# A change to a kernel

A Trainium2 kernel in raw Bass. Each change is traced through the code before it is run; then its result is given, and at the end why.

## The inputs

The reference program's inputs, by name, type and shape:

~~~text
x: float32 [8, 128, 128]
ctx_1024: float32 [8, 128, 128]
g_xattn: float32 [1]
g_ffn: float32 [1]
L0_xattn_Wq: float32 [128, 128]
L0_xattn_bq: float32 [128]
L0_xattn_Wk: float32 [128, 128]
L0_xattn_bk: float32 [128]
L0_xattn_Wv: float32 [128, 128]
L0_xattn_bv: float32 [128]
L0_xattn_Wo: float32 [128, 128]
L0_xattn_bo: float32 [128]
L0_ffn_gate_w: float32 [16, 128]
L0_ffn_gate_bias: float32 [16]
L0_ffn_w1: float32 [16, 96, 128]
L0_ffn_w2: float32 [16, 128, 96]
L0_ffn_w3: float32 [16, 96, 128]
L0_ffn_ws1: float32 [96, 128]
L0_ffn_ws2: float32 [128, 96]
L0_ffn_ws3: float32 [96, 128]
~~~

## The kernel

This version passes the check below. Parts that the changes do not touch are left out, as marked.

~~~python
from contextlib import ExitStack
import numpy as np
import concourse.bass as bass
from concourse import mybir
F32 = mybir.dt.float32
F32R = mybir.dt.float32r
I32 = mybir.dt.int32
BF16 = mybir.dt.bfloat16
ALU = mybir.AluOpType
ACT = mybir.ActivationFunctionType
AX_X = mybir.AxisListType.X
B, S, D = 8, 128, 128
H = 16
DK = D // H
NT = B * S
NHALF = 2
HB = B // NHALF
HT = NT // NHALF
QT = NT // 4
NQ = NT // QT
QB = QT // S
HP = H // 2
NE, NI, NG = 16, 96, 4
EG = NE // NG
TOP_G, TOP_E = 2, 4
SCALE = 2.5
EPS = 1e-5
PARTS = 3
MPARTS = 2
SLOTS = {"q": (0, 0, 0, 1, 1, 2), "k": (0, 1, 2, 0, 1, 0)}
NS = len(SLOTS["q"])
KROWS = NS * DK
MROWS = KROWS + MPARTS
NBLK = NE * NI // 128 + 1
SENT, MASKED, TAKEN = -3e38, -1e38, 3e38
def rows_of(k):
    return (NE * NI, NE * NI + NI) if k == 0 else ((k - 1) * 128, k * 128)
def flamingo(nc, x, k_pack, ctxT1, w_pack, vectors, w13T, w2T, out):
    with ExitStack() as stack:
        def sb(name, shape, dt=F32):
            return stack.enter_context(nc.sbuf_tensor(name, shape, dt))
        def sem(name):
            return stack.enter_context(nc.semaphore(name))
# ... lines 44 to 51 left out
        x2_sb = sb("x2_sb", [128, B, D])
# ... lines 53 to 57 left out
        tg = sb("tg", [128, 2])
# ... lines 59 to 61 left out
        w2hi, w2lo = sb("w2hi", [128, NBLK, D], F32R), sb("w2lo", [128, NBLK, D], F32R)
        identF, identB = sb("identF", [128, 128]), sb("identB", [128, 128], BF16)
        rest = sb("rest", [128, 2, QT])
        part = {"q": sb("qpart", [128, 2, NS, QT], BF16), "k": sb("kpart", [128, 2, NS, QT], BF16)}
        QS = [sb(f"QS{h}", [128, HP, 2, HT], BF16) for h in range(NHALF)]
        KS = [sb(f"KS{h}", [128, HP, HT], BF16) for h in range(NHALF)]
        v_pad = sb("v_pad", [128, B, H, 32])
        PT = sb("PT", [128, 2, H, S])
# ... lines 70 to 72 left out
        OA = sb("OA", [128, 4 * S])
# ... lines 74 to 79 left out
        nt = sb("nt", [128, 3, B])
        x2T = sb("x2T", [128, HT])
        x2hi = [sb(f"x2hi{h}", [128, HT], F32R) for h in range(NHALF)]
        x2lo = [sb(f"x2lo{h}", [128, HT], F32R) for h in range(NHALF)]
        eneg = sb("eneg", [128, HB, NE])
        score = sb("score", [128, HB, NE])
# ... lines 86 to 98 left out
        combpart = sb("combpart", [128, HB, PARTS, NE], BF16)
        combT = [sb(f"combT{h}", [PARTS * NE, HT], BF16) for h in range(NHALF)]
        sel = sb("sel", [PARTS * NE, NE, NI], BF16)
        products = QS[0][:, :, :, :].bitcast(F32).rearrange("p a b c -> p (a b c)")\
            .rearrange("p (i q) -> p i q", q=HT)
        hact, silu = products[:, 0:HBUF, :], products[:, HBUF:HBUF + 2, :]
        su = KS[0][:, :, :].bitcast(F32).rearrange("p a b -> p (a b)")\
            .rearrange("p (i q) -> p i q", q=HT)
        hhi, hlo = sb("hhi", [128, HBUF, HT], F32R), sb("hlo", [128, HBUF, HT], F32R)
        yT = PT[:, 0, 0:HB, :].rearrange("p h q -> p (h q)")
        o_sb = xb_sb
        scr = {t: [nc.dram_tensor(f"scr_{t}{c}", [H * DK, NS * QT], BF16, kind="Internal").ap()
                   for c in range(NQ)] for t in "qk"}
        ps = stack.enter_context(nc.psum_tensor("ps", [128, 8, 512], F32))
# ... lines 113 to 130 left out
        s1_done, max_read = sem("s1_done"), sem("max_read")
        parts_done, mt_done, mt_copied = sem("parts_done"), sem("mt_done"), sem("mt_copied")
        m_in = [sem("m_in0"), sem("m_in1")]
        s2_done, exp_done, pv_done, oa_ready = (sem("s2_done"), sem("exp_done"), sem("pv_done"),
                                                sem("oa_ready"))
        ot_done, on_ready, onT_done, onT_ready = (sem("ot_done"), sem("on_ready"), sem("onT_done"),
                                                  sem("onT_ready"))
        wo_done, x2_done = sem("wo_done"), sem("x2_done")
        x2T_ps, x2T_copied, x2hi_ready, x2lo_ready = (sem("x2T_ps"), sem("x2T_copied"),
                                                      sem("x2hi_ready"), sem("x2lo_ready"))
        logit_done, eneg_ready, comb_ready = sem("logit_done"), sem("eneg_ready"), sem("comb_ready")
        combT_ps, combT_ready = sem("combT_ps"), sem("combT_ready")
        g_done, u_done, c_done = sem("g_done"), sem("u_done"), sem("c_done")
        silu_done, u_read, h_done = sem("silu_done"), sem("u_read"), sem("h_done")
        hhi_done, hlo_done, hy_done = sem("hhi_done"), sem("hlo_done"), sem("hy_done")
        yT_ready, y_ps, out_ready, out_sent = (sem("yT_ready"), sem("y_ps"), sem("out_ready"),
                                               sem("out_sent"))
        block = stack.enter_context(nc.Block())
        S1B, S2B, OB, TB, MB = (0, 6), 2, 4, 5, 7
        YB, TYB = (6, 7), 6
        GB, UB, CB = (0, 2), (1, 3), (4, 5)
        combT_bank = ps[0:PARTS * NE, MB, 0:HT // 2].bitcast(BF16)
        def mT_ps(b):
            return ps[0:2 * MPARTS * HP, TB if b < 3 else OB, S:S + S // 2].bitcast(BF16)
        def bank(n, cols=512):
            return ps[:, n, 0:cols]
        def set_stacks(eng, c):
            cols = slice(QT * (c % 2) // 2, QT * (c % 2) // 2 + QT // 2)
            eng.memset(KS[c // 2][:, :, :].bitcast(F32)[:, :, cols], ONES2).then_inc(stack_set[c], 1)
            eng.memset(QS[c // 2][:, :, :, :].bitcast(F32)[:, :, :, cols], 0.0)\
                .then_inc(stack_set[c], 1)
        def ctxT(first, n):
            if first < QT:
                return k_sb[:, D + 2 + first:D + 2 + first + n]
            return ctx1_sb[:, first - QT:first - QT + n]
        def tok(b):
            return b // HB, slice((b % HB) * S, (b % HB + 1) * S)
        def routed(s):
            return s - s // NBLK
        def wait_u_read(eng, s):
            if s >= 0 and s % NBLK:
                eng.wait_ge(u_read, routed(s))
            elif s >= 0:
                eng.wait_ge(h_done, s + 1)
        PROJ = [(t, c) for c in range(NQ) for t in "kq"]
        PROJ_BANK = {("k", 0): 0, ("q", 0): 1, ("k", 1): 4, ("q", 1): 5, ("k", 2): 3, ("q", 2): 4}
        MID, LOW = {"q": (3, 4), "k": (1, 4)}, {"q": 5, "k": 2}
        def proj_ps(t, c):
            cols = slice(QT * (c == 3), QT * (c == 3) + QT)
            return ps[:, PROJ_BANK[t, min(c, 2)], cols]
        def gather(eng, n):
            t, c = PROJ[n]
            cols = slice(QT * (c % 2), QT * (c % 2) + QT)
            eng.wait_ge(scr_out[t][c], 16)
            eng.wait_ge(stack_set[c], 2)
            for ph in range(2):
                src = scr[t][c][HP * DK * ph:HP * DK * (ph + 1), :]
                rows = slice(64 * ph, 64 * ph + KROWS)
                eng.dma_start(QS[c // 2][rows, :, ph, cols] if t == "q" else KS[c // 2][rows, :, cols],
                              src.rearrange("(h d) (s t) -> (d s) h t", d=DK, s=NS)
                              ).then_inc(stacked[t][c], 16)
        @block.sync
        def _(sp):
            sp.dma_start(x_sb[:, 0:QB, :], x[0:QB].rearrange("b s d -> s b d")).then_inc(x0_in, 16)
            sp.dma_start(k_sb[:, :], k_pack).then_inc(kp_in, 16)
            sp.dma_start(x_sb[:, QB:B, :], x[QB:B].rearrange("b s d -> s b d")).then_inc(x1_in, 16)
            sp.dma_start(ctx1_sb[:, :], ctxT1).then_inc(ctx1_in, 16)
            def spread(n):
                t, c = PROJ[n]
                if n < SPLIT_BY_DVE:
                    sp.wait_ge(slots_ready, n + 1)
                else:
                    sp.wait_ge(low_ready, n - SPLIT_BY_DVE + 1)
                sp.wait_ge(first_copied, n + 1)
                sp.dma_start(scr[t][c], part[t][:, c % 2, :, :].rearrange("p s t -> p (s t)"))\
                    .then_inc(scr_out[t][c], 16)
            spread(0)
            spread(1)
            gather(sp, 0)
            spread(2)
            gather(sp, 1)
            spread(3)
            gather(sp, 2)
            gather(sp, 3)
            spread(4)
            spread(5)
            for b in range(B):
                h, ts = tok(b)
                sp.wait_ge(mt_copied, b + 1)
                for ph in range(2):
                    n = MPARTS * HP
                    sp.dma_start(QS[h][64 * ph + KROWS:64 * ph + MROWS, :, ph, ts],
                                 mT_sb[n * ph:n * ph + n, b % 2, :]).then_inc(m_in[b % 2], 16)
                if b == 0:
                    spread(6)
                    spread(7)
            for h in range(NHALF):
                sp.wait_ge(out_ready, h + 1)
                sp.dma_start(out[HB * h:HB * h + HB].rearrange("b s d -> s b d"),
                             o_sb[:, HB * h:HB * h + HB, :]).then_inc(out_sent, 16)
            sp.wait_ge(out_sent, 16 * NHALF)
        @block.gpsimd
        def _(pool):
            steps = [0]
            def step(ins):
                steps[0] += 1
                ins.then_inc(pool_step, 1)
                pool.wait_ge(pool_step, steps[0])
            step(pool.memset(identF[:, :], 0.0))
            pool.affine_select(out=identF[:, :], in_=identF[:, :], compare_op=ALU.not_equal, fill=1.0,
                               base=0, pattern=[[-1, 128]], channel_multiplier=1).then_inc(ident_ready, 1)
            pool.wait_ge(ident_ready, 1)
            pool.tensor_copy(identB[:, :], identF[:, :]).then_inc(bident_ready, 1)
            set_stacks(pool, 1)
            step(pool.memset(v_pad[:, :, :, :], 0.0))
            pool.memset(v_pad[:, :, :, DK:DK + 1], 1.0).then_inc(vpad_ready, 1)
            pool.wait_ge(ln_ready, 1)
            for b in range(2 * QB, B):
                pool.tensor_scalar(xn_sb[:, b, :], x_sb[:, b, :], mv[:, b, 0:1], nt[:, 1, b:b + 1],
                                   ALU.subtract, ALU.mult).then_inc(xn_rest_ready, 1)
            for c in range(2, NQ):
                set_stacks(pool, c)
            for n in range(SPLIT_BY_DVE, len(PROJ)):
                t, c = PROJ[n]
                pool.wait_ge(mid_ready, n - SPLIT_BY_DVE + 1)
# ... lines 256 to 263 left out
            pool.wait_ge(tanh_ready, 1)
            step(pool.tensor_scalar(bo_sb, bo_sb, tg[:, 0:1], None, ALU.mult))
            pool.wait_ge(x0_in, 16)
            pool.wait_ge(x1_in, 16)
# ... lines 268 to 294 left out
            w2_sb = w_stage[:, :].rearrange("p (k n) -> p k n", n=D)
            pool.tensor_tensor(w2lo[0:NI, 0, :], w2_sb[0:NI, 0, :], w2hi[0:NI, 0, :].bitcast(F32),
                               ALU.subtract)
            pool.tensor_tensor(w2lo[:, 1:NBLK, :], w2_sb[:, 1:NBLK, :],
                               w2hi[:, 1:NBLK, :].bitcast(F32), ALU.subtract).then_inc(wsplit, 1)
            def low_x2(h):
                pool.wait_ge(x2T_copied, h + 1)
                pool.wait_ge(x2hi_ready, h + 1)
                pool.tensor_tensor(x2lo[h][:, :], x2T[:, :], x2hi[h][:, :].bitcast(F32),
                                   ALU.subtract).then_inc(x2lo_ready, 1)
            low_x2(0)
            for s in range(2 * NBLK - 2):
                r = rows_of(s % NBLK)
                n = r[1] - r[0]
                pool.wait_ge(hhi_done, s + 1)
                if s >= HBUF:
                    pool.wait_ge(hy_done, s + 1 - HBUF)
                pool.tensor_tensor(hlo[0:n, s % HBUF, :], hact[0:n, s % HBUF, :],
                                   hhi[0:n, s % HBUF, :].bitcast(F32), ALU.subtract).then_inc(hlo_done, 1)
                if s == X2T_AT - 1:
                    low_x2(1)
        @block.scalar
        def _(act):
# ... lines 318 to 320 left out
            def first_part(n):
                t, c = PROJ[n]
                act.wait_ge(kproj if t == "k" else qproj, min(c, 2) + 1)
                if c >= 2:
                    act.wait_ge(scr_out[t][c - 2], 16)
                if c == 3:
                    act.wait_ge(rest_ready, n - 1)
                act.activation(part[t][:, c % 2, 0, :], proj_ps(t, c), ACT.Identity,
                               bias=bk_sb if t == "k" else bq_sb).then_inc(proj_moved, 1)
            def copy_first_part(n):
                t, c = PROJ[n]
                to = slice(1, 3) if t == "q" else slice(3, 6, 2)
                act.wait_ge(proj_moved, n + 1)
                act.activation(part[t][:, c % 2, to, :],
                               part[t][:, c % 2, 0:1, :].broadcast_to([128, 2, QT]),
                               ACT.Copy).then_inc(first_copied, 1)
            def second_part(n):
                t, c = PROJ[n]
                one, other = MID[t]
                act.wait_ge(rest_ready, n + 1)
                act.activation(part[t][:, c % 2, one:other + 1:other - one, :],
                               rest[:, n % 2, :].unsqueeze(1).broadcast_to([128, 2, QT]),
                               ACT.Copy).then_inc(mid_ready, 1)
            def guess_rstd(n, cols):
                act.wait_ge(var_ready, n + 1)
                act.activation(lnv[:, cols], nt[:, 0, cols], ACT.Ln).then_inc(rstd_guess, 1)
                act.wait_ge(rstd_guess, 2 * n + 1)
                act.activation(rstd[:, cols], lnv[:, cols], ACT.Exp, scale=-0.5).then_inc(rstd_guess, 1)
            def move_xnT(n):
                cols = XN_COLS[n]
                act.wait_ge(xnT_ps, n + 1)
                act.activation(xnT[:, cols], bank(2 + n % 2, cols.stop - cols.start),
                               ACT.Copy).then_inc(xnT_ready, 1)
            guess_rstd(0, slice(0, QB))
            act.dma_start(w_stage[:, 0:NE * NI + NI], w13T[:, 0, :]).then_inc(w1_in, 16)
# ... lines 356 to 373 left out
            def high_weights(i, part_no):
                if i < 2:
                    act.wait_ge((w1_in, w3_in)[i], 16)
                    half = (NE * NI + NI) // 2
                    cols = slice(half * part_no, half * part_no + half)
                    ins = act.activation(w13hi[:, i, cols], w_stage[:, cols], ACT.Copy)
                elif part_no == 0:
                    act.wait_ge(w2_in, 32)
                    act.activation(w2hi[0:NI, 0, :], w_stage[0:NI, 0:D], ACT.Copy)
                    ins = act.activation(w2hi[:, 1:7, :].rearrange("p k n -> p (k n)"),
                                         w_stage[:, D:7 * D], ACT.Copy)
                else:
                    ins = act.activation(w2hi[:, 7:NBLK, :].rearrange("p k n -> p (k n)"),
                                         w_stage[:, 7 * D:NBLK * D], ACT.Copy)
                ins.then_inc(whi_ready, 1)
            def move_maxima(b):
                act.wait_ge(mt_done, b + 1)
                if b >= 2:
                    act.wait_ge(m_in[b % 2], 32 * (b // 2))
                act.activation(mT_sb[:, b % 2, :], mT_ps(b), ACT.Copy).then_inc(mt_copied, 1)
            def exponentials(b, c):
                act.wait_ge(s2_done, 2 * b + c + 1)
                if b >= 2 and c == 0:
                    act.wait_ge(pv_done, b - 1)
                act.activation(PT[:, b % 2, :, :].rearrange("k (p h) q -> k h p q", p=2)
                               [:, 4 * c:4 * c + 4, :, :],
                               ps[:, S2B:S2B + 2, :].rearrange("k n (h p q) -> k n h p q", h=2, p=2)
                               .rearrange("k n h p q -> k (n h) p q"), ACT.Exp, scale=DK ** -0.5).then_inc(exp_done, 1)
            def move_values(b):
                act.wait_ge(pv_done, b + 1)
                if b:
                    act.wait_ge(ot_done, b)
                act.activation(OA[:, :], bank(OB), ACT.Copy).then_inc(oa_ready, 1)
            def move_onT(b):
                act.wait_ge(onT_done, b + 1)
                act.wait_ge(mt_done, min(b + 4, B))
                if b:
                    act.wait_ge(wo_done, b)
                act.activation(onT[:, :], bank(OB, S), ACT.Copy).then_inc(onT_ready, 1)
            def move_x2T(h):
                act.wait_ge(x2T_ps, h + 1)
                if h:
                    act.wait_ge(x2lo_ready, h)
                    act.wait_ge(logit_done, h)
                act.activation(x2T[:, :], bank(MB), ACT.Copy).then_inc(x2T_copied, 1)
                act.activation(x2hi[h][:, :], bank(MB), ACT.Copy).then_inc(x2hi_ready, 1)
            def sigmoid_exp(h):
                act.wait_ge(logit_done, h + 1)
                act.activation(eneg[:, :, :], ps[:, MB, 0:HB * NE].rearrange("p (t e) -> p t e", e=NE),
                               ACT.Exp, scale=-1.0).then_inc(eneg_ready, 1)
            def move_combT(h):
                act.wait_ge(combT_ps, h + 1)
                act.activation(combT[h][:, :], combT_bank, ACT.Copy).then_inc(combT_ready, 1)
            def silus(s):
                r = rows_of(s % NBLK)
                n = r[1] - r[0]
                act.wait_ge(g_done, s + 1)
                wait_u_read(act, s - 2)
                act.activation(silu[0:n, s % 2, :], ps[0:n, GB[s % 2], :],
                               ACT.Silu).then_inc(silu_done, 1)
            def high_h(s):
                r = rows_of(s % NBLK)
                n = r[1] - r[0]
                act.wait_ge(h_done, s + 1)
                if s >= HBUF:
                    act.wait_ge(hy_done, s + 1 - HBUF)
                act.activation(hhi[0:n, s % HBUF, :], hact[0:n, s % HBUF, :], ACT.Copy).then_inc(hhi_done, 1)
            def move_yT(h):
                act.wait_ge(hy_done, NBLK * (h + 1))
                if h:
                    act.wait_ge(y_ps, h)
                act.activation(yT[:, :], bank(YB[h]), ACT.Copy).then_inc(yT_ready, 1)
            for i in range(B):
                if i >= 4:
                    move_onT(i - 4)
                if i:
                    move_maxima(i - 1)
                if i == 1:
                    second_part(6)
                    second_part(7)
                    act.wait_ge(vec_in, 16)
                    act.activation(tg[:, :], gates, ACT.Tanh).then_inc(tanh_ready, 1)
                    act.preload_act_table_set("natural_log_exp_and_others")
                    high_weights(0, 0)
                    high_weights(0, 1)
                if i >= 2:
                    exponentials(i - 2, 0)
# ... lines 461 to 469 left out
                if i == 2:
                    for n in range(4, len(PROJ)):
                        gather(act, n)
            move_onT(B - 4)
            move_maxima(B - 1)
            exponentials(B - 2, 0)
            guess_rstd(2, slice(0, HB))
            move_values(B - 3)
            exponentials(B - 2, 1)
# ... lines 479 to 487 left out
            move_onT(B - 1)
            silus(1)
            high_h(0)
            for s in range(2, EARLY):
                silus(s)
                if s == EARLY - 2:
                    move_combT(0)
            for s in range(EARLY, 2 * NBLK):
                if s == EARLY:
                    for early in range(1, EARLY - 2):
                        high_h(early)
                silus(s)
                if s == X2T_AT:
                    move_x2T(1)
                high_h(s - 2)
                if s == LOGITS_AT:
                    sigmoid_exp(1)
                if s == COMBT_AT:
                    move_combT(1)
                if s == NBLK + DOWN_LAG + 1:
                    move_yT(0)
            high_h(2 * NBLK - 2)
            high_h(2 * NBLK - 1)
            move_yT(1)
        @block.vector
        def _(dve):
            steps = [0]
            def step(ins):
                steps[0] += 1
                ins.then_inc(dve_step, 1)
                dve.wait_ge(dve_step, steps[0])
            def mark(ins):
                steps[0] += 1
                ins.then_inc(dve_step, 1)
            set_stacks(dve, 0)
            def ln_stats(src, b):
                return dve.bn_stats(stats[:, b, :], src[:, b, :])
            def ln_variance(cols):
                for b in range(cols.start, cols.stop):
                    ins = dve.bn_aggr(mv[:, b, :], stats[:, b, :])
                step(ins)
                dve.tensor_scalar(nt[:, 0, cols], mv[:, cols, 1], EPS, None, ALU.add).then_inc(var_ready, 1)
            def newton_step(to, r, cols):
                step(dve.tensor_tensor(nt[:, 2, cols], r, r, ALU.mult))
                step(dve.scalar_tensor_tensor(nt[:, 2, cols], nt[:, 2, cols], -0.5, nt[:, 0, cols],
                                              ALU.mult, ALU.mult))
                step(dve.scalar_tensor_tensor(to, nt[:, 2, cols], 1.5, r, ALU.add, ALU.mult))
            def ln_refine(n, cols, for_pool=None):
                dve.wait_ge(rstd_guess, 2 * n + 2)
                newton_step(nt[:, 1, cols], rstd[:, cols], cols)
                if for_pool:
                    dve.tensor_copy(nt[:, 2, cols], nt[:, 1, cols]).then_inc(for_pool, 1)
            def ln_apply(src, cols):
                for b in range(cols.start, cols.stop):
                    dve.tensor_scalar(xn_sb[:, b, :], src[:, b, :], mv[:, b, 0:1], nt[:, 1, b:b + 1],
                                      ALU.subtract, ALU.mult).then_inc(xn_ready, 1)
# ... lines 544 to 560 left out
            def move_v(n):
                dve.wait_ge(vproj, n + 1)
                dve.tensor_tensor(
                    v_pad[:, HB * n:HB * n + HB, :, 0:DK],
                    bank((TB, OB)[n]).rearrange("p (b h d) -> p b h d", b=HB, d=DK),
                    bv_sb.rearrange("p (h d) -> p h d", d=DK).unsqueeze(1)
                    .broadcast_to([128, HB, H, DK]), ALU.add).then_inc(v_ready, 1)
            lo4, hi4 = slice(0, HB), slice(HB, B)
            def ln_all_stats(cols):
                for b in range(cols.start, cols.stop):
                    ins = ln_stats(x_sb, b)
                step(ins)
                ln_variance(cols)
            dve.wait_ge(x0_in, 16)
            ln_all_stats(slice(0, QB))
            ln_refine(0, slice(0, QB))
            ln_apply(x_sb, slice(0, QB))
            dve.wait_ge(x1_in, 16)
# ... lines 579 to 587 left out
            def maxima(b, c):
                dve.wait_ge(s1_done, 2 * b + c + 1)
                if b and c == 0:
                    dve.wait_ge(parts_done, b)
                dve.tensor_reduce(negmax[:, :, 4 * c:4 * c + 4],
                                  ps[:, S1B[c]:S1B[c] + 2, :].rearrange("q p (h k) -> q p h k", k=S),
                                  AX_X, ALU.max, negate=True).then_inc(max_read, 1)
            def maxima_parts(b):
                dve.wait_ge(max_read, 2 * b + 2)
                if b:
                    dve.wait_ge(mt_done, b)
                mark(dve.tensor_copy(maxpart[:, :, 0, :], negmax[:, :, :]))
                if b >= 4:
                    dve.wait_ge(x2_done, b - 3)
                    mark(ln_stats(x2_sb, b - 4))
                dve.wait_ge(dve_step, steps[0] - (b >= 4))
                dve.tensor_tensor(maxpart[:, :, 1, :], negmax[:, :, :], maxpart[:, :, 0, :],
                                  ALU.subtract).then_inc(parts_done, 1)
            def normalize(b):
                o = bank(TB).rearrange("q (h r) -> q h r", r=32)
                dve.wait_ge(ot_done, b + 1)
                if b:
                    dve.wait_ge(on_ready, b)
                step(dve.reciprocal(rden[:, :], o[:, :, DK]))
                if b:
                    dve.wait_ge(onT_done, b)
                dve.tensor_tensor(on_sb[:, :, :], o[:, :, 0:DK],
                                  rden[:, :].unsqueeze(2).broadcast_to([128, H, DK]),
                                  ALU.mult).then_inc(on_ready, 1)
            def residual(b):
                dve.wait_ge(wo_done, b + 1)
                if b == 0:
                    dve.wait_ge(xb_ready, 1)
                dve.scalar_tensor_tensor(x2_sb[:, b, :], bank(TB, D), tg[:, 0:1], xb_sb[:, b, :],
                                         ALU.mult, ALU.add).then_inc(x2_done, 1)
            def route_scores(h):
                dve.wait_ge(eneg_ready, h + 1)
                step(dve.tensor_scalar(eneg[:, :, :], eneg[:, :, :], 1.0, None, ALU.add))
                step(dve.reciprocal(score[:, :, :], eneg[:, :, :]))
                step(dve.tensor_tensor(biased[:, :, :], score[:, :, :],
                                       gb_sb.unsqueeze(1).broadcast_to([128, HB, NE]), ALU.add))
                by_group = biased[:, :, :].rearrange("p t (g e) -> p (t g) e", e=EG)
                dve.tensor_tensor(pairs[:, 0, :, :], by_group[:, :, 0:2], by_group[:, :, 2:4], ALU.max)
                step(dve.tensor_tensor(pairs[:, 1, :, :], by_group[:, :, 0:2], by_group[:, :, 2:4],
                                       ALU.min))
                dve.tensor_tensor(gtop[:, 0, :], pairs[:, 0, :, 0], pairs[:, 0, :, 1], ALU.max)
                dve.tensor_tensor(gtop[:, 1, :], pairs[:, 0, :, 0], pairs[:, 0, :, 1], ALU.min)
                step(dve.tensor_tensor(gtop[:, 2, :], pairs[:, 1, :, 0], pairs[:, 1, :, 1], ALU.max))
                step(dve.tensor_tensor(gtop[:, 3, :], gtop[:, 1, :], gtop[:, 2, :], ALU.max))
                step(dve.tensor_tensor(gtop[:, 4, :], gtop[:, 0, :], gtop[:, 3, :], ALU.add))
            def route_groups():
                gs = gtop[:, 4, :].rearrange("p (t g) -> p t g", g=NG)
                other = gs.unsqueeze(2).broadcast_to([128, HB, NG, NG])
                own = gs.unsqueeze(3).broadcast_to([128, HB, NG, NG])
                dve.tensor_tensor(gcmp[:, 0, :, :, :], other, own, ALU.is_gt)
                step(dve.tensor_tensor(gcmp[:, 1, :, :, :], other, own, ALU.is_equal))
                step(dve.tensor_tensor(gcmp[:, 1, :, :, :], gcmp[:, 1, :, :, :], tri[:, :, :, :], ALU.mult))
                step(dve.tensor_tensor(gcmp[:, 0, :, :, :], gcmp[:, 0, :, :, :], gcmp[:, 1, :, :, :],
                                       ALU.add))
                step(dve.tensor_reduce(gpen[:, 0, :],
                                       gcmp[:, 0, :, :, :].rearrange("p t g o -> p (t g) o"),
                                       AX_X, ALU.add))
                step(dve.tensor_scalar(gpen[:, 1, :], gpen[:, 0, :], TOP_G - 0.5, MASKED,
                                       ALU.is_ge, ALU.mult))
                step(dve.tensor_tensor(
                    masked[:, :, 0:NE].rearrange("p t (g e) -> p t g e", e=EG),
                    biased[:, :, :].rearrange("p t (g e) -> p t g e", e=EG),
                    gpen[:, 1, :].rearrange("p (t g) -> p t g", g=NG).unsqueeze(3)
                    .broadcast_to([128, HB, NG, EG]), ALU.add))
            def route_top():
                for t in range(HB):
                    ins = dve.max(top8[:, t, :], masked[:, t, :])
                step(ins)
                step(dve.memset(top8[:, :, TOP_E:8], SENT))
                for t in range(HB):
                    ins = dve.match_replace(taken[:, t, :], top8[:, t, :], masked[:, t, :], TAKEN)
                step(ins)
            def route_sums():
                step(dve.scalar_tensor_tensor(wsel[:, :, :], taken[:, :, 0:NE], TAKEN / 2,
                                              score[:, :, :], ALU.is_ge, ALU.mult))
                step(dve.tensor_reduce(wsum[:, 0, :], wsel[:, :, :], AX_X, ALU.add))
            def route_weights():
                step(dve.tensor_scalar(wsum[:, 1, :], wsum[:, 0, :], 1e-20, None, ALU.add))
                step(dve.reciprocal(wsum[:, 2, :], wsum[:, 1, :]))
                step(dve.scalar_tensor_tensor(comb[:, :, :], wsel[:, :, :], SCALE,
                                              wsum[:, 2, :].unsqueeze(2).broadcast_to([128, HB, NE]),
                                              ALU.mult, ALU.mult))
            def route_parts(h):
                if h:
                    dve.wait_ge(combT_ps, h)
                step(dve.tensor_copy(combpart[:, :, 0, :], comb[:, :, :]))
                step(dve.tensor_tensor(combrest[:, :, :], comb[:, :, :], combpart[:, :, 0, :],
                                       ALU.subtract))
                step(dve.tensor_copy(combpart[:, :, 1, :], combrest[:, :, :]))
                dve.tensor_tensor(combpart[:, :, 2, :], combrest[:, :, :], combpart[:, :, 1, :],
                                  ALU.subtract).then_inc(comb_ready, 1)
            def times_u(s):
                if s % NBLK:
                    dve.wait_ge(silu_done, s + 1)
                    dve.wait_ge(u_done, s + 1)
                    if s >= 4:
                        dve.wait_ge(h_done, s - 3)
                    dve.tensor_tensor(su[:, s % 4, :], silu[:, s % 2, :], ps[:, UB[s % 2], :],
                                      ALU.mult).then_inc(u_read, 1)
            def times_weight(s):
                if s >= HBUF:
                    dve.wait_ge(hlo_done, s + 1 - HBUF)
                    dve.wait_ge(hhi_done, s + 1 - HBUF)
                if s % NBLK == 0:
                    dve.wait_ge(silu_done, s + 1)
                    dve.wait_ge(u_done, s + 1)
                    dve.tensor_tensor(hact[0:NI, s % HBUF, :], silu[0:NI, s % 2, :],
                                      ps[0:NI, UB[s % 2], :], ALU.mult).then_inc(h_done, 1)
                else:
                    dve.wait_ge(u_read, routed(s))
                    dve.wait_ge(c_done, routed(s))
                    dve.tensor_tensor(hact[:, s % HBUF, :], su[:, s % 4, :], ps[:, CB[s % 2], :],
                                      ALU.mult).then_inc(h_done, 1)
            def finish(h):
                dve.wait_ge(y_ps, h + 1)
                dve.scalar_tensor_tensor(o_sb[:, HB * h:HB * h + HB, :].rearrange("p b d -> p (b d)"),
                                         bank(TYB), tg[:, 1:2],
                                         x2_sb[:, HB * h:HB * h + HB, :].rearrange("p b d -> p (b d)"),
                                         ALU.mult, ALU.add).then_inc(out_ready, 1)
            for i in range(B):
                if i >= 4:
                    normalize(i - 4)
                maxima(i, 0)
                maxima(i, 1)
                if i >= 4:
                    residual(i - 4)
                maxima_parts(i)
                if i == HB + 3:
                    dve.wait_ge(dve_step, steps[0])
                    ln_variance(lo4)
                if i == 2:
                    move_v(1)
                if i == 0:
# ... lines 726 to 733 left out
            ln_refine(2, lo4)
            dve.wait_ge(xnT_ps, len(XN_COLS))
            ln_apply(x2_sb, lo4)
            normalize(B - 3)
            residual(B - 3)
            dve.wait_ge(consts, 2)
            route_scores(0)
            normalize(B - 2)
            route_groups()
            residual(B - 2)
            route_top()
            normalize(B - 1)
            times_weight(0)
            times_u(1)
            route_sums()
# ... lines 749 to 754 left out
            for b in range(HB, B):
                mark(ln_stats(x2_sb, b))
            times_weight(1)
            dve.wait_ge(dve_step, steps[0])
            ln_variance(hi4)
            root = (nt[:, 1, hi4], rstd[:, hi4])
            dve.wait_ge(var_ready, 4)
            mark(dve.tensor_scalar(root[1].bitcast(I32), nt[:, 0, hi4].bitcast(I32),
                                   -0.5, RSQRT_BITS, ALU.mult, ALU.add))
            for s in range(EARLY - 1, 2 * NBLK):
                times_u(s)
                if s == EARLY - 1:
                    times_weight(s - 2)
                if s != NBLK + 1:
                    times_weight(s - 1)
                if s == NBLK:
                    times_weight(s)
                if s == EARLY:
                    dve.wait_ge(dve_step, steps[0])
                    newton_step(root[0], root[1], hi4)
                    newton_step(root[1], root[0], hi4)
                    newton_step(root[0], root[1], hi4)
                if s == EARLY + 1:
                    ln_apply(x2_sb, hi4)
                if s == LOGITS_AT:
                    route_scores(1)
                if s == LOGITS_AT + 1:
                    route_groups()
                if s == LOGITS_AT + 2:
                    route_top()
                if s == LOGITS_AT + 3:
                    route_sums()
                    route_weights()
                if s == LOGITS_AT + 4:
                    route_parts(1)
                if s == NBLK + DOWN_LAG + 3:
                    finish(0)
            times_weight(2 * NBLK - 1)
            for s in range(2 * NBLK - 2, 2 * NBLK):
                dve.wait_ge(hhi_done, s + 1)
                dve.wait_ge(hlo_done, s)
                dve.wait_ge(hy_done, s + 1 - HBUF)
                dve.tensor_tensor(hlo[:, s % HBUF, :], hact[:, s % HBUF, :],
                                  hhi[:, s % HBUF, :].bitcast(F32), ALU.subtract).then_inc(hlo_done, 1)
            finish(1)
        @block.tensor
        def _(pe):
            def matmul(o, lhsT, rhs, start=True, stop=True):
                return pe.matmul(o, lhsT, rhs, start=start, stop=stop)
            def project_v(n):
                pe.wait_ge(rest_ready, (4, len(PROJ))[n])
                for b in range(HB * n, HB * n + HB):
                    ins = matmul(ps[:, (TB, OB)[n], (b % HB) * D:(b % HB + 1) * D], ctxT(b * S, S), wv_sb)
                ins.then_inc(vproj, 1)
            def transpose_xn(n):
                cols = XN_COLS[n]
                if n == 2:
                    pe.wait_ge(xnT_ready, 1)
                for b in range(cols.start // S, cols.stop // S):
                    if b < 2 * QB:
                        pe.wait_ge(xn_ready, b + 1)
                    else:
                        pe.wait_ge(xn_rest_ready, b - 2 * QB + 1)
                    at = b * S - cols.start
                    ins = pe.transpose(ps[:, 2 + n % 2, at:at + S], xn_sb[:, b, :], identF[:, :])
                ins.then_inc(xnT_ps, 1)
            def project_k(n):
                cols = XN_COLS[n]
                if n == 1:
                    pe.wait_ge(ctx1_in, 16)
                if n == 2:
                    pe.wait_ge(xnT_ready, 2)
                matmul(bank(PROJ_BANK["k", n], cols.stop - cols.start), wk_sb,
                       ctxT(cols.start, cols.stop - cols.start)).then_inc(kproj, 1)
            def project_q(n):
                cols = XN_COLS[n]
                pe.wait_ge(xnT_ready, n + 1)
                if n == 2:
                    pe.wait_ge(rest_ready, 3)
                matmul(bank(PROJ_BANK["q", n], cols.stop - cols.start), wq_sb,
                       xnT[:, cols]).then_inc(qproj, 1)
            pe.wait_ge(kp_in, 16)
# ... lines 837 to 846 left out
            def scores(b, c):
                n = 2 * b + c
                h, ts = tok(b)
                if c == 0 and b % QB == 0:
                    pe.wait_ge(stacked["k"][b // QB], 32)
                    pe.wait_ge(stacked["q"][b // QB], 32)
                if n >= 2:
                    pe.wait_ge(max_read, n - 1)
                for i in range(4):
                    for ph in range(2):
                        hp = 4 * c + i
                        ins = matmul(ps[:, S1B[c] + ph, i * S:(i + 1) * S], QS[h][:, hp, ph, ts],
                                     KS[h][:, hp, ts])
                ins.then_inc(s1_done, 1)
# ... lines 861 to 874 left out
            def transpose_maxima(b):
                pe.wait_ge(parts_done, b + 1)
                if b == 0:
                    pe.wait_ge(bident_ready, 1)
                    pe.wait_ge(v_ready, 1)
                else:
                    pe.wait_ge(mt_copied, b)
                if b >= 3:
                    pe.wait_ge(oa_ready, b - 2)
                pe.transpose(mT_ps(b), maxpart[:, :, :, :].rearrange("q p r h -> q (p r h)"),
                             identB[:, :]).then_inc(mt_done, 1)
# ... lines 886 to 898 left out
            def transpose_values(b):
                pe.wait_ge(oa_ready, b + 1)
                if b:
                    pe.wait_ge(x2_done, b)
                else:
                    pe.wait_ge(mt_copied, 3)
                for g in range(4):
                    ins = pe.transpose(ps[:, TB, g * S:(g + 1) * S], OA[:, g * S:(g + 1) * S],
                                       identF[:, :])
                ins.then_inc(ot_done, 1)
            def transpose_normalized(b):
                pe.wait_ge(on_ready, b + 1)
                pe.transpose(bank(OB, S), on_sb[:, :, :].rearrange("q h d -> q (h d)"),
                             identF[:, :]).then_inc(onT_done, 1)
            def project_out(b):
                pe.wait_ge(onT_ready, b + 1)
                pe.wait_ge(on_ready, b + 1)
                matmul(bank(TB, D), onT[:, :], wo_sb).then_inc(wo_done, 1)
            def transpose_x2(h):
                if h:
                    pe.wait_ge(combT_ready, h)
                else:
                    pe.wait_ge(max_read, 2 * B)
                for b in range(HB * h, HB * h + HB):
                    pe.wait_ge(xn_ready, 2 * QB + b + 1)
                    ins = pe.transpose(ps[:, MB, (b % HB) * S:(b % HB + 1) * S], xn_sb[:, b, :],
                                       identF[:, :])
                ins.then_inc(x2T_ps, 1)
            def logits(h):
                pe.wait_ge(x2T_copied, h + 1)
                pe.wait_ge(x2hi_ready, h + 1)
                for t in range(HB):
                    ins = matmul(ps[:, MB, t * NE:(t + 1) * NE], x2T[:, t * S:(t + 1) * S], gw_sb)
                ins.then_inc(logit_done, 1)
            def transpose_comb(h):
                pe.wait_ge(comb_ready, h + 1)
                for t in range(HB):
                    ins = pe.transpose(combT_bank[:, t * S:(t + 1) * S],
                                       combpart[:, t, :, :].rearrange("p r e -> p (r e)"), identB[:, :])
                ins.then_inc(combT_ps, 1)
            def split_product(o, whi, wlo, hi, lo, start=True, stop=True):
                matmul(o, whi, hi, start=start, stop=False)
                matmul(o, whi, lo, start=False, stop=False)
                return matmul(o, wlo, hi, start=False, stop=stop)
            def up_g(s):
                h, k = divmod(s, NBLK)
                r = rows_of(k)
                n = r[1] - r[0]
                cols = slice(*r)
                if k == 0:
                    pe.wait_ge(x2lo_ready, h + 1)
# ... lines 950 to 954 left out
                if s >= 2:
                    pe.wait_ge(silu_done, s - 1)
                split_product(ps[0:n, GB[s % 2], :], w13hi[:, 0, cols], w13lo[:, 0, cols],
                              x2hi[h][:, :], x2lo[h][:, :]).then_inc(g_done, 1)
            def up_u(s):
                h, k = divmod(s, NBLK)
                r = rows_of(k)
                n = r[1] - r[0]
                cols = slice(*r)
                wait_u_read(pe, s - 2)
                split_product(ps[0:n, UB[s % 2], :], w13hi[:, 1, cols], w13lo[:, 1, cols],
                              x2hi[h][:, :], x2lo[h][:, :]).then_inc(u_done, 1)
            def up(s):
                up_g(s)
                up_u(s)
            def weights(s):
                h, k = divmod(s, NBLK)
                cols = slice(*rows_of(k))
                if k:
                    if k == 1:
                        pe.wait_ge(combT_ready, h + 1)
                    if s == 1:
                        pe.wait_ge(sel_ready, 1)
                    if s == 1:
                        pe.wait_ge(x2_done, B)
                    if s == 2:
                        pe.wait_ge(onT_ready, B)
                    if s >= 2:
                        pe.wait_ge(h_done, s - 1)
                    matmul(ps[:, CB[s % 2], :], sel[:, :, :].rearrange("p e i -> p (e i)")[:, cols],
                           combT[h][:, :]).then_inc(c_done, 1)
            def down(s):
                h, k = divmod(s, NBLK)
                r = rows_of(k)
                n = r[1] - r[0]
                pe.wait_ge(hhi_done, s + 1)
                pe.wait_ge(hlo_done, s + 1)
                if s == 0:
                    pe.wait_ge(wsplit, 3)
                if s == NBLK:
                    pe.wait_ge(combT_ready, NHALF)
                split_product(bank(YB[h]), w2hi[0:n, k, :], w2lo[0:n, k, :], hhi[0:n, s % HBUF, :],
                              hlo[0:n, s % HBUF, :], start=(k == 0), stop=(k == NBLK - 1)).then_inc(hy_done, 1)
            def transpose_y(h):
                pe.wait_ge(yT_ready, h + 1)
                if h:
                    pe.wait_ge(out_ready, h)
                for t in range(HB):
                    ins = pe.transpose(ps[:, TYB, t * D:(t + 1) * D], yT[:, t * S:(t + 1) * S],
                                       identF[:, :])
                ins.then_inc(y_ps, 1)
            scores(0, 0)
            for i in range(B):
                if i and i < 4:
                    transpose_maxima(i - 1)
                scores(i, 1)
                if i >= 4:
                    transpose_normalized(i - 4)
                    transpose_maxima(i - 1)
                if i == 0:
                    project_q(2)
                    project_v(0)
                if i >= 2:
                    scores_less_max(i - 2, 0)
                if i == 2:
# ... lines 1020 to 1063 left out
            for s in range(EARLY, 2 * NBLK + DOWN_LAG):
                if s < 2 * NBLK:
                    up_g(s)
                    if s == X2T_AT:
                        transpose_x2(1)
                    if s == LOGITS_AT:
                        logits(1)
                    if s == COMBT_AT:
                        transpose_comb(1)
                    up_u(s)
                if s <= EARLY + 1:
                    weights(s - 2)
                elif s < 2 * NBLK:
                    weights(s - 1)
                if s == 2 * NBLK - 1:
                    weights(s)
                if s > EARLY:
                    down(s - DOWN_LAG - (s == EARLY + 1))
                if s == EARLY + 1:
                    weights(s - 1)
                    down(s - DOWN_LAG)
                if s == NBLK + DOWN_LAG + 2:
                    transpose_y(0)
            transpose_y(1)
ONES2 = float(np.array([0x3F803F80], np.uint32).view(np.float32)[0])
RSQRT_BITS = float(0x5F3759DF)
XN_COLS = (slice(0, QT), slice(QT, 2 * QT), slice(2 * QT, NT))
SPLIT_BY_DVE = 4
DOWN_LAG = 4
HBUF = 4
X2T_AT, LOGITS_AT, COMBT_AT = 8, 9, 15
EARLY = 5
def kernel(x, ctx_1024, g_xattn, g_ffn, L0_xattn_Wq, L0_xattn_bq, L0_xattn_Wk, L0_xattn_bk,
           L0_xattn_Wv, L0_xattn_bv, L0_xattn_Wo, L0_xattn_bo, L0_ffn_gate_w, L0_ffn_gate_bias,
           L0_ffn_w1, L0_ffn_w2, L0_ffn_w3, L0_ffn_ws1, L0_ffn_ws2, L0_ffn_ws3):
    import concourse.bacc as bacc
    from concourse.bass_utils import run_bass_kernel_spmd
    def column(a):
        return np.asarray(a).reshape(D, 1)
    def side_by_side(*arrays):
        return np.ascontiguousarray(np.concatenate([np.asarray(a) for a in arrays], -1))
    def features_first(w, shared):
        return np.concatenate([np.asarray(w).reshape(NE * NI, D), np.asarray(shared)], 0).T
    ctxT = np.asarray(ctx_1024).reshape(NT, D).T
# ... lines 1108 to 1119 left out
    }
    nc = bacc.Bacc("TRN2", target_bir_lowering=False, num_devices=1)
    args = [nc.dram_tensor(f"in_{n}", a.shape, mybir.dt.from_np(a.dtype), kind="ExternalInput").ap()
            for n, a in arrays.items()]
    out = nc.dram_tensor("out", (B, S, D), F32, kind="ExternalOutput").ap()
# ... lines 1125 to 1128 left out
~~~

## The check

Each version is built for the chip and then run in the instruction-level simulator with its race detector on. The run must end, and the outputs must be finite and agree with the reference within bounds. A version can fail by a data race, a semaphore race, a deadlock, NaN or inf, wrong values, a read of memory that it has not written, or a refusal by the build. The simulator fills memory that was never written with NaN and refuses most reads of bytes that still belong to an earlier tile.

## Change 1, to the kernel above

~~~diff
--- before.py
+++ after.py
@@ -143,11 +143,11 @@
         g_done, u_done, c_done = sem("g_done"), sem("u_done"), sem("c_done")
         silu_done, u_read, h_done = sem("silu_done"), sem("u_read"), sem("h_done")
         hhi_done, hlo_done, hy_done = sem("hhi_done"), sem("hlo_done"), sem("hy_done")
-        yT_ready, y_ps, out_ready, out_sent = (sem("yT_ready"), sem("y_ps"), sem("out_ready"),
-                                               sem("out_sent"))
+        yT_ready, yT_rest_ready, y_ps, out_ready, out_sent = (
+            sem("yT_ready"), sem("yT_rest_ready"), sem("y_ps"), sem("out_ready"), sem("out_sent"))
         block = stack.enter_context(nc.Block())
         S1B, S2B, OB, TB, MB = (0, 6), 2, 4, 5, 7
-        YB, TYB = (6, 7), 6
+        YB, TYB = (6, 7), (6, 6, 7)
         GB, UB, CB = (0, 2), (1, 3), (4, 5)
         combT_bank = ps[0:PARTS * NE, MB, 0:HT // 2].bitcast(BF16)
         def mT_ps(b):
@@ -189,6 +189,10 @@
                 eng.dma_start(QS[c // 2][rows, :, ph, cols] if t == "q" else KS[c // 2][rows, :, cols],
                               src.rearrange("(h d) (s t) -> (d s) h t", d=DK, s=NS)
                               ).then_inc(stacked[t][c], 16)
+        def send_out(eng, n):
+            batches = slice(OUT_BATCHES[n].start, OUT_BATCHES[n].stop)
+            eng.dma_start(out[batches].rearrange("b s d -> s b d"),
+                          o_sb[:, batches, :]).then_inc(out_sent, 16)
         @block.sync
         def _(sp):
             sp.dma_start(x_sb[:, 0:QB, :], x[0:QB].rearrange("b s d -> s b d")).then_inc(x0_in, 16)
@@ -224,11 +228,10 @@
                 if b == 0:
                     spread(6)
                     spread(7)
-            for h in range(NHALF):
-                sp.wait_ge(out_ready, h + 1)
-                sp.dma_start(out[HB * h:HB * h + HB].rearrange("b s d -> s b d"),
-                             o_sb[:, HB * h:HB * h + HB, :]).then_inc(out_sent, 16)
-            sp.wait_ge(out_sent, 16 * NHALF)
+            for n in range(2):
+                sp.wait_ge(out_ready, n + 1)
+                send_out(sp, n)
+            sp.wait_ge(out_sent, 16 * len(OUT_BATCHES))
         @block.gpsimd
         def _(pool):
             steps = [0]
@@ -440,9 +443,10 @@
                 act.activation(hhi[0:n, s % HBUF, :], hact[0:n, s % HBUF, :], ACT.Copy).then_inc(hhi_done, 1)
             def move_yT(h):
                 act.wait_ge(hy_done, NBLK * (h + 1))
+                n = (HT, HT // 2)[h]
                 if h:
                     act.wait_ge(y_ps, h)
-                act.activation(yT[:, :], bank(YB[h]), ACT.Copy).then_inc(yT_ready, 1)
+                act.activation(yT[:, 0:n], bank(YB[h], n), ACT.Copy).then_inc(yT_ready, 1)
             for i in range(B):
                 if i >= 4:
                     move_onT(i - 4)
@@ -509,6 +513,8 @@
             high_h(2 * NBLK - 2)
             high_h(2 * NBLK - 1)
             move_yT(1)
+            act.wait_ge(out_ready, 3)
+            send_out(act, 2)
         @block.vector
         def _(dve):
             steps = [0]
@@ -703,11 +709,12 @@
                     dve.wait_ge(c_done, routed(s))
                     dve.tensor_tensor(hact[:, s % HBUF, :], su[:, s % 4, :], ps[:, CB[s % 2], :],
                                       ALU.mult).then_inc(h_done, 1)
-            def finish(h):
-                dve.wait_ge(y_ps, h + 1)
-                dve.scalar_tensor_tensor(o_sb[:, HB * h:HB * h + HB, :].rearrange("p b d -> p (b d)"),
-                                         bank(TYB), tg[:, 1:2],
-                                         x2_sb[:, HB * h:HB * h + HB, :].rearrange("p b d -> p (b d)"),
+            def finish(n):
+                batches = slice(OUT_BATCHES[n].start, OUT_BATCHES[n].stop)
+                dve.wait_ge(y_ps, n + 1)
+                dve.scalar_tensor_tensor(o_sb[:, batches, :].rearrange("p b d -> p (b d)"),
+                                         bank(TYB[n], len(OUT_BATCHES[n]) * D), tg[:, 1:2],
+                                         x2_sb[:, batches, :].rearrange("p b d -> p (b d)"),
                                          ALU.mult, ALU.add).then_inc(out_ready, 1)
             for i in range(B):
                 if i >= 4:
@@ -767,8 +774,6 @@
                     times_weight(s - 2)
                 if s != NBLK + 1:
                     times_weight(s - 1)
-                if s == NBLK:
-                    times_weight(s)
                 if s == EARLY:
                     dve.wait_ge(dve_step, steps[0])
                     newton_step(root[0], root[1], hi4)
@@ -787,6 +792,8 @@
                     route_weights()
                 if s == LOGITS_AT + 4:
                     route_parts(1)
+                if s == NBLK:
+                    times_weight(s)
                 if s == NBLK + DOWN_LAG + 3:
                     finish(0)
             times_weight(2 * NBLK - 1)
@@ -796,7 +803,10 @@
                 dve.wait_ge(hy_done, s + 1 - HBUF)
                 dve.tensor_tensor(hlo[:, s % HBUF, :], hact[:, s % HBUF, :],
                                   hhi[:, s % HBUF, :].bitcast(F32), ALU.subtract).then_inc(hlo_done, 1)
+            dve.wait_ge(hy_done, NHALF * NBLK)
+            dve.tensor_copy(yT[:, HT // 2:HT], ps[:, YB[1], HT // 2:HT]).then_inc(yT_rest_ready, 1)
             finish(1)
+            finish(2)
         @block.tensor
         def _(pe):
             def matmul(o, lhsT, rhs, start=True, stop=True):
@@ -987,21 +997,20 @@
                 h, k = divmod(s, NBLK)
                 r = rows_of(k)
                 n = r[1] - r[0]
-                pe.wait_ge(hhi_done, s + 1)
-                pe.wait_ge(hlo_done, s + 1)
                 if s == 0:
                     pe.wait_ge(wsplit, 3)
                 if s == NBLK:
                     pe.wait_ge(combT_ready, NHALF)
-                split_product(bank(YB[h]), w2hi[0:n, k, :], w2lo[0:n, k, :], hhi[0:n, s % HBUF, :],
-                              hlo[0:n, s % HBUF, :], start=(k == 0), stop=(k == NBLK - 1)).then_inc(hy_done, 1)
-            def transpose_y(h):
-                pe.wait_ge(yT_ready, h + 1)
-                if h:
-                    pe.wait_ge(out_ready, h)
-                for t in range(HB):
-                    ins = pe.transpose(ps[:, TYB, t * D:(t + 1) * D], yT[:, t * S:(t + 1) * S],
-                                       identF[:, :])
+                pe.wait_ge(hhi_done, s + 1)
+                matmul(bank(YB[h]), w2hi[0:n, k, :], hhi[0:n, s % HBUF, :], start=(k == 0), stop=False)
+                matmul(bank(YB[h]), w2lo[0:n, k, :], hhi[0:n, s % HBUF, :], start=False, stop=False)
+                pe.wait_ge(hlo_done, s + 1)
+                matmul(bank(YB[h]), w2hi[0:n, k, :], hlo[0:n, s % HBUF, :], start=False,
+                       stop=(k == NBLK - 1)).then_inc(hy_done, 1)
+            def transpose_y(n):
+                for t, b in enumerate(OUT_BATCHES[n]):
+                    ins = pe.transpose(ps[:, TYB[n], t * D:(t + 1) * D],
+                                       yT[:, (b % HB) * S:(b % HB + 1) * S], identF[:, :])
                 ins.then_inc(y_ps, 1)
             scores(0, 0)
             for i in range(B):
@@ -1083,12 +1092,18 @@
                     weights(s - 1)
                     down(s - DOWN_LAG)
                 if s == NBLK + DOWN_LAG + 2:
+                    pe.wait_ge(yT_ready, 1)
                     transpose_y(0)
+            pe.wait_ge(yT_ready, 2)
+            pe.wait_ge(out_ready, 1)
             transpose_y(1)
+            pe.wait_ge(yT_rest_ready, 1)
+            transpose_y(2)
 ONES2 = float(np.array([0x3F803F80], np.uint32).view(np.float32)[0])
 RSQRT_BITS = float(0x5F3759DF)
 XN_COLS = (slice(0, QT), slice(QT, 2 * QT), slice(2 * QT, NT))
 SPLIT_BY_DVE = 4
+OUT_BATCHES = (range(0, HB), range(HB, HB + QB), range(HB + QB, B))
 DOWN_LAG = 4
 HBUF = 4
 X2T_AT, LOGITS_AT, COMBT_AT = 8, 9, 15
~~~

### Trace

**Step 1. The diff, hunk by hunk.**
- Semaphores: `yT_rest_ready` is added. `TYB` becomes (6, 6, 7), and `YB` stays (6, 7).
- `send_out(eng, n)` is new: it moves `o_sb[:, batches, :]` to `out` and adds 16 to `out_sent`.
- SP now sends pieces 0 and 1 and waits for `out_sent` 48.
- `move_yT(h)`: ACT copies 512 columns for h=0 and only 256 for h=1, from bank 6 or 7.
- ACT tail: waits for `out_ready` 3, then sends piece 2.
- `finish(n)`: three pieces of 512, 256 and 256 columns from banks 6, 6 and 7.
- DVE: `times_weight(13)` moves behind the routing calls of the same trip.
- DVE tail: `tensor_copy` of bank 7 columns 256:512 into `yT[:, 256:512]`, then `finish(1)` and `finish(2)`.
- `down(s)`: product order becomes whi·hhi, wlo·hhi, whi·hlo, with the `hlo_done` wait before the third.
- `transpose_y(n)`: its waits move to the callers. `OUT_BATCHES` = (0..3, 4..5, 6..7).

**Step 2. Constants.** NBLK = 16·96/128 + 1 = 13, HT = 512, HB = 4, QB = 2. `NHALF * NBLK` = 26 equals the `hy_done` increments of s = 0..25. `OUT_BATCHES` is module level and is defined before `kernel` calls the function. Its `range` objects have `start` and `stop`.

**Step 3. Does moving `times_weight(13)` lose or cycle anything?** At s=13, `times_u(13)` does nothing because 13 % 13 = 0, and `times_weight(12)` runs. LOGITS_AT + 4 = 13, so `route_parts(1)` now precedes `times_weight(13)`. It waits only for `combT_ps` 1 and its own steps. That count comes from `transpose_comb(0)`, which feeds `move_combT(0)`, issued by ACT before its s=5 trip. It does not depend on h 13. At s=14, `if s != NBLK + 1` skips the repeat, so `h_done` is still raised in order 12, 13, 14. There is no cycle.

**Step 4. The new `down`.** The first matmul has `start=(k == 0)` and clears the bank's bits, and the next two accumulate. They read `hhi[s % 4]` after `hhi_done` s+1. The third reads `hlo` after `hlo_done` s+1 and raises `hy_done`. The Trainium skill states that matmuls complete in program order, so `hy_done` covers all three. For s=0 `wsplit` 3 still precedes the `w2lo` read, and for s=13 `combT_ready` 2 still precedes the write to bank 7. For s=25, DVE needs `hhi_done` 26, `hlo_done` 25 and `hy_done` 22. PE reaches down(21) without needing hlo 25, so this closes.

**Step 5. Piece 0.** PE waits for `yT_ready` 1 at s=19, then transposes four blocks of yT into bank 6. ACT has finished reading bank 6 because `yT_ready` is on its copy. At s=20 DVE runs `finish(0)` after `y_ps` 1 and raises `out_ready` to 1. SP sends batches 0..3.

**Step 6. Does the DVE write to `yT[:, 256:512]` overtake an older reader?** The older reader is `transpose_y(0)`, which increments `y_ps` on its last transpose. DVE waited for `y_ps` 1 in `finish(0)`, earlier in its own stream. ACT's first write was finished before that transpose. The second ACT write covers only `yT[:, 0:256]`, so the SBUF bytes are disjoint.

**Step 7. Pieces 1 and 2 on PE.** For piece 1, `yT_ready` 2 makes columns 0:256 valid, and `out_ready` 1 frees bank 6. Batches 4 and 5 map to yT columns 0:256. For piece 2, `yT_rest_ready` 1 makes columns 256:512 valid. Bank 7 then has no reader left: ACT's read is covered by `yT_ready` 2 and DVE's by `yT_rest_ready` 1. `finish(1)` reads bank 6 while PE may write bank 7, which are different banks. `finish(2)` waits for `y_ps` 3.

**Step 8. Sends.** `out_ready` comes only from DVE. `out_sent` rises by 16 three times and SP waits for 48, a value only all three can reach, so sharing it between two queues gives no early pass.

**Step 9. Who reads bank 7 after `hy_done` 26?** ACT:
`act.wait_ge(hy_done, NBLK * (h + 1))`, then `act.wait_ge(y_ps, h)`, then `act.activation(yT[:, 0:n], bank(YB[h], n), ACT.Copy)`.
With h=1 this is bank 7 columns 0:256 on 128 partitions, and `y_ps` 1 was met long before. DVE:
`dve.wait_ge(hy_done, NHALF * NBLK)`, then `dve.tensor_copy(yT[:, HT // 2:HT], ps[:, YB[1], HT // 2:HT])`.
This is bank 7 columns 256:512 on the same 128 partitions.
Both are released by the same increment, the 26th. DVE's preceding work, hlo 25, was needed for that increment, and so was ACT's `high_h(25)`. Both engines are therefore parked at the wait and start together. No semaphore lies between the two reads: `yT_ready` and `yT_rest_ready` are waited for only by PE.

**Step 10. Are two reads at disjoint columns a conflict?** The PSUM page of the Trainium skill says that a ScalarE read with a VectorE read in one bank and quadrant collides, disjoint columns included, with wrong data returned. The reads share all four quadrants.

**Step 11. Does the passing code order such pairs?** `first_part` has `if c == 3: act.wait_ge(rest_ready, n - 1)`. For n=6 that is `rest_ready` 5, the remainder of (k, 2). `proj_ps` puts (k, 2) and (k, 3) in bank 3, at columns 0:256 and 256:512. The part slots differ (0 and 1), and slot 1's reuse has its own `scr_out` wait. The producing line for `rest` is left out, but the printed lines leave bank sharing as the apparent purpose. `move_onT` likewise waits for `mt_done`, although those transposes use other columns of OB. The new pair lacks any such order.

**Step 12. Weighing.** Buffers, counts, accumulation flags and waits on PE hold. Left-out lines in kernel, scores_less_max, split, up_g and values do not bear on the tail. The one fault is the unordered ACT and DVE access to bank 7 after `hy_done` 26, which overlaps on every schedule. The remaining doubt is whether the detector counts read against read. The forecast is a PSUM bank conflict.

Verdict before the run: it fails with a data race (chance of passing: 35 in 100).

### Result

The version failed with a data race.

~~~text
PsumBankConflict: PSUM bank conflict (core 0): Activation READ(ps) and the earlier DVE READ(ps) both use PSUM bank 7, partitions 0-31, and nothing orders them: the earlier instruction is DVE instruction #272 and engine Activation is only synchronized with DVE instructions through #271.
Prior Instruction I-1304 : DVE TensorCopy wait:S[hy_done]>=26 out=[dt.float32@PT_set+256:[[4096, 128], [1, 256]]] in=[dt.float32@ps_set+3840:[[4096, 128], [1, 256]]]  update:S[yT_rest_ready]++1
Current Instruction I-652 : ACT Activation wait:S[y_ps]>=1 out=[dt.float32@PT_set:[[4096, 128], [1, 256]]] in=[dt.float32@ps_set+3584:[[4096, 128], [1, 256]], 0, 1, 0] func=ActivationFunctionType.Copy  update:S[yT_ready]++1
~~~

## Trying a fix

Step 9 already names this pair. ACT I-652 is `move_yT(1)`, reading `ps_set+3584` (bank 7, columns 0:256); DVE I-1304 is the tail `tensor_copy` from `ps_set+3840`, columns 256:512. ACT is synchronized only through DVE #271, the copy is #272. The copy needs a wait for `yT_ready` 2.

~~~diff
--- before.py
+++ after.py
@@ -805,4 +805,5 @@
                                   hhi[:, s % HBUF, :].bitcast(F32), ALU.subtract).then_inc(hlo_done, 1)
             dve.wait_ge(hy_done, NHALF * NBLK)
+            dve.wait_ge(yT_ready, NHALF)
             dve.tensor_copy(yT[:, HT // 2:HT], ps[:, YB[1], HT // 2:HT]).then_inc(yT_rest_ready, 1)
             finish(1)
~~~

`yT_ready` 2 comes from the completion of ACT's bank 7 read, so DVE's copy must follow it. ACT needs only `hy_done` 26 and `y_ps` 1 for that read, both independent of this copy, so no cycle forms. No count changes. `transpose_y(1)` can still run beside the copy: it writes bank 6 and reads other yT columns. The remaining risk is a tail fault that this one hid, such as the three sends. Chance of passing: 93 in 100.

The patched version passed the check.

The pass confirms that a wait for `yT_ready` 2 before DVE's copy is enough for the check; the patched version was not run on a chip. The patch cures the fault: DVE's read of bank 7 starts only after ACT's has completed. It gives up the overlap of the two reads, while the split, `transpose_y(1)` beside DVE's copy and the three sends stay. The feared tail fault did not show. The printed lines show no second such pair.

## Why change 1 failed

Two engines may not use one PSUM bank and quadrant at once, reads and disjoint columns included. The rule comes from the message and from the skill's PSUM page, which measured ScalarE-read with VectorE-read raising the error and mostly returning wrong data; on a chip these reads could return wrong data where they overlap. Before the change one ACT copy read the whole bank, so no second reader needed an order.

The trace in hindsight. The forecast of the change was right. Step 9 decided it by following both reads to one shared increment, and step 10 supplied the rule for reads at disjoint columns; both hold. The result settles step 12's doubt: the detector does count a read against a read. The pass of the patched version agrees with step 12 that this was the one fault that the check finds. Step 11 rested partly on left-out lines, where `rest` is produced, and said so. That the engines "start together" (step 9) and overlap "on every schedule" (step 12) is not shown by the message, which reports only a missing order.

To carry over. When two of TensorE, ScalarE and VectorE access PSUM, as when an evacuation is split by columns, check that a semaphore orders the two accesses, reads included, or that they lie in different banks or quadrants. A shared wait on the producer orders neither against the other.
